# A change to a kernel

A Trainium2 kernel in raw Bass. Each change is traced through the code before it is run; then its result is given, and at the end why.

## The inputs

From the reference program:

~~~python
kernel_name = 'mk_prb_d1_jaxref_r4_d2ff12'
_drawn_inputs = setup_inputs
def setup_inputs(seed: int=0):
    np.random.seed(seed)
    _w = jnp.asarray
    def _L0_attn_setup():
        import jax, jax.numpy as jnp
        import numpy as np
        B, S, E, H = (2, 512, 256, 16)
        D = E // H
        NEG_INF = -1e+30
        def alibi_slopes(n_head):
            return jnp.asarray([2.0 ** (-8.0 * (i + 1) / n_head) for i in range(n_head)], dtype=jnp.float32)
        key = jax.random.key(seed)
        ks = jax.random.split(key, 5)
        scale = 0.02
        return {'x': jax.random.normal(ks[0], (B, S, E), dtype=jnp.float32), 'W_kqv': jax.random.normal(ks[1], (E, 3 * E), dtype=jnp.float32) * scale, 'b_kqv': jnp.zeros((3 * E,), dtype=jnp.float32), 'W_proj': jax.random.normal(ks[2], (E, E), dtype=jnp.float32) * scale, 'b_proj': jnp.zeros((E,), dtype=jnp.float32), 'slopes': alibi_slopes(H)}
    _L0_attn_in = _L0_attn_setup()
    def _L0_ffn_setup():
        import jax, jax.numpy as jnp
        import numpy as np
        key = jax.random.key(seed)
        k0, k1, k2, k3 = jax.random.split(key, 4)
        B, S, D, F, E = (8, 512, 256, 512, 8)
        x = jax.random.normal(k0, (B, S, D), dtype=jnp.float32)
        Wg = jax.random.normal(k1, (D, E), dtype=jnp.float32) * 0.02
        W1 = jax.random.normal(k2, (E, D, F), dtype=jnp.float32) * 0.02
        W2 = jax.random.normal(k3, (E, F, D), dtype=jnp.float32) * 0.02
        return {'x': x, 'Wg': Wg, 'W1': W1, 'W2': W2}
    _L0_ffn_in = _L0_ffn_setup()
    _d = {'L0_attn_x': _L0_attn_in['x'], 'L0_attn_W_kqv': _L0_attn_in['W_kqv'], 'L0_attn_b_kqv': _L0_attn_in['b_kqv'], 'L0_attn_W_proj': _L0_attn_in['W_proj'], 'L0_attn_b_proj': _L0_attn_in['b_proj'], 'L0_attn_slopes': _L0_attn_in['slopes'], 'L0_ffn_Wg': _L0_ffn_in['Wg'], 'L0_ffn_W1': _L0_ffn_in['W1'], 'L0_ffn_W2': _L0_ffn_in['W2']}
    _x0 = _d['L0_attn_x']
    _d['L0_attn_x'] = jax.random.normal(jax.random.fold_in(jax.random.key(seed), 1), (8, 512, 256), dtype=_x0.dtype)
    del _x0
    return _d
def setup_inputs(seed=0):
    import zlib
    import numpy as np
    out = dict(_drawn_inputs(seed))
    spreads = {'L0_attn_b_kqv': (0.0, 0.278), 'L0_attn_b_proj': (0.0, 0.1)}
    factors = {'L0_ffn_Wg': 4.0, 'L0_ffn_W1': 3.803, 'L0_ffn_W2': 3.721, 'L0_attn_slopes': 2.909}
    for name, (base, spread) in spreads.items():
        noise = np.random.default_rng([zlib.crc32(name.encode()), seed]).standard_normal(out[name].shape)
        drawn = base * np.exp(spread * noise) if base else spread * noise
        out[name] = jnp.asarray(drawn.astype(out[name].dtype))
    for name, factor in factors.items():
        out[name] = (out[name] * factor).astype(out[name].dtype)
    return out
~~~

## The kernel

This version passes the check below. Parts that the changes do not touch are left out, as marked.

~~~python
from contextlib import ExitStack
import concourse.bass as bass
from concourse import mybir
F32, F16, BF16 = mybir.dt.float32, mybir.dt.float16, mybir.dt.bfloat16
I32, U32 = mybir.dt.int32, mybir.dt.uint32
U8 = mybir.dt.uint8
ALU = mybir.AluOpType
ACT = mybir.ActivationFunctionType
AX = mybir.AxisListType.X
P = 128
B, S, E, H, D = 8, 512, 256, 16, 16
T = B * S
NT = T // P
TB = S // P
EC = E // P
X, FF = 8, 512
# ... lines 17 to 28 left out
HG = 4
NG = H // HG
# ... lines 31 to 39 left out
HALF = 64
R_DATA = 3
BLOCKS = 3
ROWS = BLOCKS * D
# ... lines 44 to 46 left out
FARS = HALF - R_FREE
FAR = -(-S // (FARS + 1))
MID = 256
VW = D + 1
ROW = 2 * E + 4
BITS = 30
ROUTED = 4
SCATTERS = [(5, 2), (5, 3), (6, 0), (6, 1), (6, 2), (6, 3), (7, 0), (7, 1)]
# ... lines 55 to 61 stand in the diff
NU = len(UNITS)
PARTS = [(e, (i,), ts) for i in range(2) for ts in ((0,), (1, 3)) for e in range(2)] + [(e, (0, 1), (2,)) for e in range(2)]
NSJ = len(PARTS)
SLOTS_ROW = NSJ * NG
LEAD = 10
EARLY_C = {1: 0, 3: 1}
EARLY = len(EARLY_C) + TB
# ... lines 69 to 75 stand in the diff
TOTAL_AT = {at_slot(n, u + 5): it for it, (n, u) in enumerate(STEPS)}
TAKE_AT = {at_slot(n, u + 6): it for it, (n, u) in enumerate(STEPS)}
assert 2 * len(STEPS) == BITS
UNITS_BY = lambda n, u: min((n * SLOTS_ROW + u + LEAD) // 2, NU * NG * (B - 1))
UNITS_AT = lambda n, u: range(UNITS_BY(n, u) if n + u else 0, UNITS_BY(n, u + 1))
TURN = SLOTS_ROW - LEAD + 1
PROJECT = {(2, 7): 0, (2, 9): 1, (3, 4): 2, (3, 7): 3}
RESIDUAL = {(2, 8): 0, (3, 0): 1, (3, 5): 2, (3, 8): 3}
PROJECT_LAST = {(2, 9): 0, (3, 1): 1, (3, 4): 2, (3, 6): 3}
# ... lines 85 to 92 stand in the diff
    qk_d = [nc.dram_tensor(f"{n}_parts", [B, 2, r, NP * S], F16, kind="Internal").ap() for n, r in (("k", ROWS), ("q", QROWS))]
    xa_d = nc.dram_tensor("x_plus_attention", [T, E], F32, kind="Internal").ap()
    ws_d = nc.dram_tensor("expert_parts", [X, P, 2, 2, 1024], F16, kind="Internal").ap()
    xs_d = nc.dram_tensor("sorted_rows", [TILES * P, ROW], F16, kind="Internal").ap()
    xs_words = xs_d.bitcast(I32)
    out_rows = out.rearrange("b s e -> (b s) e")
    xa_t = xa_d.rearrange("(b t p) e -> b p t e", p=P, t=TB)
    with ExitStack() as ctx:
        sb_at = {}
        def sb(name, shape, dt):
            sb_at[name] = -(-nc.sbuf_base // 32) * 32
            return ctx.enter_context(nc.sbuf_tensor(name, shape, dt))
        def sem(name):
            return ctx.enter_context(nc.semaphore(name))
        def sems(name, n=2):
            return [sem(f"{name}{i}") for i in range(n)]
        ps = ctx.enter_context(nc.psum_tensor("ps", [P, 8, 512], F32))
        bank = [ps[:, i, :] for i in range(8)]
        id16 = sb("id16", [P, P], F16)
        idf = sb("idf", [P, P], F32)
# ... lines 113 to 118 left out
        id64 = sb("id64", [P, HALF], BF16)
# ... lines 120 to 124 left out
        x_last = tables[:, 0:TB * E].rearrange("p (t e) -> p t e", t=TB)
        iot = sb("iot", [P, TILES * X], I32)
        w_h = sb("w_h", [P, EC, 3 * E + X], F16)
        w_l = sb("w_l", [P, EC, 3 * E + X], F16)
# ... lines 129 to 134 left out
        qs = sb("qs", [P, 2, NP, S], F16)
        w2_low = sb("w2_low", [P, X, 1024], F16)
        ks = sb("ks", [P, 2, NP, S], F16)
        pr_all = sb("pr_all", [P, 8, W_ALL], F32)
# ... lines 139 to 149 stand in the diff
        w_low = sb("w_low", [P, 2, 512], F16)
        lg = sb("lg", [P, NT, X], F32)
# ... lines 152 to 161 left out
        found = sb("found", [P, 1], I32)
# ... lines 163 to 169 left out
        pos = sb("pos", [P, NT], I32)
        ecmp = sb("ecmp", [P, TILES, X], F32)
# ... lines 172 to 183 stand in the diff
            n = n_bytes // 4
            v = flat[:, at[0]:at[0] + n]
# ... lines 186 to 189 left out
        xin = [cut(4096, F32, "p (t e) -> p t e", t=TB) for _ in range(3)]
        xn = cut(4096, F32, "p (t e) -> p t e", t=TB)
        xt = [cut(4096, F16, "p (a k n) -> p a k n", a=2, k=EC) for _ in range(2)]
        pt = [[cut(2048, F16, "p (s n) -> p s n", s=2) for _ in range(4)] for _ in range(2)]
# ... lines 194 to 196 left out
        token = sb("token", [P, 8, 2], I32)
        bst = sb("bst", [P, TB, 6], F32)
        mv = sb("mv", [P, TB, 2], F32)
        std = sb("std", [P, TB], F32)
        rstd = sb("rstd", [P, TB], F32)
# ... lines 202 to 214 left out
        const_made = sem("const_made")
        pool_step = sem("pool_step")
        w_in, b_in, sl_in, cst_in = sem("w_in"), sem("b_in"), sem("sl_in"), sem("cst_in")
        x0_high, wl_made = sem("x0_high"), sem("wl_made")
        dve_step = sem("dve_step")
        act_step = sem("act_step")
        w_split = sem("w_split")
        x_in, x_free = sems("x_in", 3), sem("x_free")
        stats = sem("stats")
        std_made = sem("std_made")
        xn_made, xw_made = sem("xn_made"), sem("xw_made")
        t_made, t_used = sem("t_made"), sem("t_used")
        qk_made, hi_made, lo_made = sem("qk_made"), sem("hi_made"), sem("lo_made")
        parts_out = [sems(f"parts_out{p}_", 4) for p in range(2)]
        v_made, v_used = sem("v_made"), sem("v_used")
        we_in, we_hi, we_lo, we_out = sems("we_in"), sem("we_hi"), sem("we_lo"), sems("we_out")
        sl_made, al_made, rows_in = sem("sl_made"), sem("al_made"), sems("rows_in", 3)
        lg_made, exp8, pr_made = sem("lg_made"), sem("exp8"), sem("pr_made")
        grp_in = [sems(f"grp_in{p}_", NG) for p in range(2)]
        xr_in, xa_out = sem("xr_in"), sem("xa_out")
# ... lines 235 to 241 stand in the diff
        masks_made = sem("masks_made")
        pos_made, scattered, list_init, w1_in, w2_in = sem("pos_made"), sems("scattered", X), sem("list_init"), sem("w1_in"), sem("w2_in")
        xs_in, xT_in, h_made, hg_made, hh_made, hl_made, o_made, ob_made = (
            sems("xs_in", SLOTS), sems("xT_in", SLOTS), sem("h_made"), sem("hg_made"), sem("hh_made"),
# ... lines 246 to 257 stand in the diff
        def after(eng, signal, value):
            if not isinstance(value, int) or value > 0:
                eng.wait_ge(signal, value)
        def wait_apart(eng, signal, value):
            eng.wait_ge(signal, value)
            eng.sem_inc(apart, 1)
        def score_bank(v):
# ... lines 265 to 270 stand in the diff
        def halves(st, rows):
            return [st[HALF * e + rows.start:HALF * e + rows.stop] for e in range(2)]
# ... lines 273 to 275 left out
        def shift_half(eng, n, e):
            for r in range(2):
                row = HALF * e + R_SHIFT + r
                eng.dma_start(qs[row:row + 1, n % 2].rearrange("p c (t q) -> p (c t) q", q=P),
                              cc[NP * TB * e:NP * TB * (e + 1), r, :]).then_inc(c_in[n % 2], 16)
        @block.sync
        def _(sp):
            sp.dma_start(xin[0], x_t[0]).then_inc(x_in[0], 16)
            sp.dma_start(wk_f[:, :, 0:3 * E], w_kqv.rearrange("(k p) c -> p k c", p=P)).then_inc(w_in, 16)
            sp.dma_start(wk_f[:, :, 3 * E:], wg.rearrange("(k p) c -> p k c", p=P)).then_inc(w_in, 16)
            for c in range(4):
                sp.dma_start(bqk[:, c:c + 1], b_kqv[c * P:(c + 1) * P].rearrange("(h d) -> d h", d=D),
                             allow_slow_non_contiguous=True).then_inc(b_in, 16)
            sp.dma_start(sl[0:3, 0, :], slopes.partition_broadcast(3)).then_inc(sl_in, 16)
            sp.dma_start(wp[:, :, :], w_proj.rearrange("(i p) n -> p i n", p=P)).then_inc(cst_in, 16)
# ... lines 291 to 293 left out
            def alibi_rows():
                sp.wait_ge(al_made, NP)
                for p in range(2):
                    sp.dma_start(qs[HALF:HALF + 3, p], qs[0:3, 1]).then_inc(rows_in[1], 16)
# ... lines 298 to 314 left out
            for n in range(B):
                if n == 1:
                    sp.wait_ge(const_made, 9)
                    sp.dma_start(qk_d[1][:, :, ROWS:QROWS, :].rearrange("b a r m -> (b a) (r m)"),
                                 empty[0:2 * B, 0:S][:, None, :].broadcast_to([2 * B, 2 * NP, S])).then_inc(zrows_in, 16)
# ... lines 320 to 337 left out
            def load_quarter(q):
                x_, a_, j = q // 2 % X, q // (2 * X), q % 2
                after(sp, we_lo, q - 1)
# ... lines 341 to 350 left out
                    sp.dma_start(ws_d[x_, :, part, a_, j * 512:(j + 1) * 512], wq_part[j][part]).then_inc(we_out[j], 16)
            def shift_rows(n):
# ... lines 353 to 366 stand in the diff
            sp.wait_ge(v_made, NT)
# ... lines 368 to 374 left out
            for n in range(B):
                for g in range(NG):
# ... lines 377 to 382 left out
                        shift_rows(n + 1)
# ... lines 384 to 398 stand in the diff
                        load_x(n)
# ... lines 400 to 407 stand in the diff
                        for j in range(2):
# ... lines 409 to 414 left out
            sp.wait_ge(y_made, NG * B - 1)
# ... lines 416 to 444 left out
        def _(pool):
            step = [0]
            def mark(ins):
                step[0] += 1
                ins.then_inc(pool_step, 1)
                pool.wait_ge(pool_step, step[0])
# ... lines 451 to 489 left out
            for p in range(2):
                pool.memset(vt[:, 4 * p:4 * p + 4].rearrange("p b t h w -> p (b t h) w")[:, :, D:VW], 1.0).then_inc(const_made, 1)
# ... lines 492 to 495 left out
            def empty_list(part):
                n_ = TILES // FILLS
                pool.dma_start(xs_words.rearrange("(s p) c -> p s c", p=P)[:, part * n_:(part + 1) * n_, :],
                               empty[:, :].bitcast(I32)[:, None, :].broadcast_to([P, n_, ROW // 2])).then_inc(list_init, 16)
# ... lines 500 to 526 left out
            def constant_rows(e):
                def constants(dst, src):
                    n = dst.shape[0]
                    pool.dma_start(dst, c_rows[src][:, None, :].broadcast_to([n, dst.shape[1], S])).then_inc(rows_in[0], 16)
                r0 = HALF * e
# ... lines 532 to 539 left out
            def slope_rows(e):
                for c in range(0, NP, 2):
                    pool.tensor_copy(qs[0:3, e, c:c + 2], sl[0:3, 6, :].rearrange("p (c e) -> p e c", e=2)[:, e, c:c + 2, None]
                                     .broadcast_to([3, 2, S])).then_inc(al_made, 1)
# ... lines 544 to 559 left out
            mark(pool.iota(xnp[:, :, 2 * E:2 * E + 2].bitcast(I32).rearrange("p t a -> p (t a)"), pattern=[[P, NT]], base=0,
# ... lines 561 to 571 left out
            def expert_low(q):
                j = q % 2
                pool.wait_ge(we_hi, q + 1)
# ... lines 575 to 587 stand in the diff
                else:
                    pool.wait_ge(x_last_in, 16)
                rows = xr[:, :, :] if n < B - 1 else x_last
                for t in range(TB):
                    last = pool.tensor_tensor(rows[:, t, :], rows[:, t, :], xb[:, :], ALU.add)
                last.then_inc(xr_made, 1)
            def scatter(t):
                pool.indirect_dma_start(out=xs_words, out_offset=bass.IndirectOffsetOnAxis(ap=pos[:, t:t + 1].bitcast(U32), axis=0),
                                        in_=xnp[:, t, :].bitcast(I32), in_offset=None).then_inc(scattered[t // PER_EXPERT], 16)
# ... lines 597 to 601 left out
            for n in range(B):
                for g in range(NG):
                    G = NG * n + g
                    hg = HG * (g % 2)
# ... lines 606 to 608 left out
                    for i in range(2):
                        pool.wait_ge(exp_made, NSJ * G + 4 * (i + 1))
                        h0 = hg + 2 * i
                        if n < MASKED:
                            for h in (h0, h0 + 1):
                                causal(pr_all[:, h, 0:2 * S].rearrange("p (t q) -> p t q", q=S)[:, :, 0:P], 2)
                            causal(pr_all[:, h0:h0 + 2, W_AT[3]:W_AT[3] + P], 2)
                        if i == 0 and n < X - 1:
                            expert_low(NQ * (n + 1) + g)
# ... lines 618 to 627 stand in the diff
                        pool.wait_ge(xb_made, 1)
                        add_bias(0)
                    elif n > 1 and g == 0:
# ... lines 631 to 647 left out
            pool.wait_ge(y_made, NG * B)
# ... lines 649 to 664 left out
        def _(act):
# ... lines 666 to 668 left out
            def take_rows(n):
                act.wait_ge(t_made, n + 1)
                after(act, v_made, 4 * (n - 1))
                act.activation(xt[n % 2][:, 0].rearrange("p k n -> p (k n)"), bank[0].bitcast(F16), ACT.Copy).then_inc(t_used, 1)
# ... lines 673 to 679 left out
            act.activation(xnp[:, 0:TB, 0:E], xn, ACT.Copy).then_inc(x0_high, 1)
            act.wait_ge(w_in, 32)
            for k in range(EC):
                act.activation(w_h[:, k, 0:2 * E].rearrange("p (c d h) -> p c d h", d=D, h=8),
                               wk_f[:, k, 0:2 * E].rearrange("p (c h d) -> p c d h", d=D, h=8),
                               ACT.Copy, scale=WQ).then_inc(w_split, 1)
            act.activation(w_h[:, :, 2 * E:], wk_f[:, :, 2 * E:], ACT.Copy, scale=WS).then_inc(w_split, 1)
# ... lines 687 to 689 left out
            act.activation(bqk[:, :], bqk[:, :], ACT.Copy, scale=WQ).then_inc(act_step, 1)
# ... lines 691 to 693 left out
            for n in range(B):
                def hi(c):
                    act.wait_ge(qk_made, 4 * n + c + 1)
                    after(act, parts_out[n % 2][c], 32 * (n // 2))
                    act.activation(pt[n % 2][c][:, 0, :], bank[2 + c], ACT.Identity, bias=bqk[:, c:c + 1]).then_inc(hi_made, 1)
# ... lines 699 to 707 left out
                for t in range(TB):
                    act.wait_ge(v_made, 4 * n + t + 1)
                    vb = bank[6 + t % 2]
                    act.activation(vt[:, n, t, :, 0:D], vb[:, 0:E].rearrange("p (h d) -> p h d", h=H), ACT.Copy, scale=1.0 / WS)
                    act.activation(lg[:, 4 * n + t, :], vb[:, E:E + X], ACT.Copy, scale=1.0 / WS).then_inc(v_used, 1)
            act.wait_ge(lg_made, 1)
            act.activation(pe8[:, :, :], lg[:, :, :], ACT.Exp).then_inc(exp8, 1)
            def expert_high(q):
                j = q % 2
                act.wait_ge(we_in[j], 16 * (q // 2 + 1))
                after(act, we_out[j], 32 * min(q // 2, X) + 16 * max(q // 2 - X, 0))
                act.activation(high_part(q), wq[j], ACT.Copy, scale=WS)
# ... lines 720 to 727 stand in the diff
                    shift_half(act, 0, 1)
                expert_high(q)
            for n in range(B):
                for g in range(NG):
                    G = NG * n + g
                    after(act, y_made, G - 1)
                    for k, (e, cs, ts) in enumerate(PARTS):
                        v = NSJ * G + k
                        src, c0, h0 = score_bank(v), W_AT[ts[0]], HG * (g % 2) + e + 2 * cs[0]
                        if len(cs) == 2:
                            src, dst = src.rearrange("p (c n) -> p c n", c=2), pr_all[:, h0:h0 + 3:2, c0:c0 + S // 2]
                        else:
# ... lines 740 to 756 stand in the diff
            def cross(s):
                q = s % HID
                act.wait_ge(h_made, s + 1)
                after(act, hl_made, s - HID + 1)
                act.activation(hg[:, q, :].rearrange("p (f n) -> p f n", f=FC), hidden(s)[:, :, 1, :],
                               ACT.Copy).then_inc(cross_out, 1)
            def gelu(s):
                q = s % HID
                act.wait_ge(h_summed, s + 1)
                act.activation(hg[:, q, :], hg[:, q, :], ACT.Gelu, scale=1.0 / WS).then_inc(hg_made, 1)
            def high(s):
                q = s % HID
                act.wait_ge(hg_made, s + 1)
                after(act, o_made, s - HID + 1)
                act.activation(hh[:, q, 0, :], hg[:, q, :], ACT.Copy).then_inc(hh_made, 1)
# ... lines 772 to 782 left out
        def _(dve):
            step = [0]
            def mark(ins):
                step[0] += 1
                ins.then_inc(dve_step, 1)
                dve.wait_ge(dve_step, step[0])
# ... lines 789 to 810 left out
            dve.tensor_tensor(xnp[:, 0:TB, E:2 * E], xn, xnp[:, 0:TB, 0:E], ALU.subtract).then_inc(xw_made, 1)
# ... lines 812 to 819 left out
            def take_low(n):
                dve.wait_ge(t_made, n + 1)
                after(dve, v_made, 4 * (n - 1))
                dve.tensor_copy(xt[n % 2][:, 1].rearrange("p k n -> p (k n)"), bank[1].bitcast(F16)).then_inc(t_used, 1)
            take_low(0)
            dve.wait_ge(w_split, 3)
            dve.scalar_tensor_tensor(out=w_l[:, :, 2 * E:], in0=wk_f[:, :, 2 * E:], scalar=WS, in1=w_h[:, :, 2 * E:],
                                     op0=ALU.mult, op1=ALU.subtract).then_inc(wl_made, 1)
# ... lines 828 to 875 left out
            bc = lambda ap: ap[:, :, None].broadcast_to([P, NT, X])
# ... lines 877 to 879 left out
            dve.memset(bank[6], 0.0).then_inc(y_zero, 1)
            dve.wait_ge(bias_made, 1)
            dve.tensor_tensor(xb[:, :], bank[7][:, 0:E], xb[:, :], ALU.add).then_inc(xb_made, 1)
            def make_shift(n1):
# ... lines 884 to 886 left out
                v = bank[7][0:HALF, 256:256 + P]
# ... lines 888 to 907 stand in the diff
                dve.tensor_tensor(xr[:, t, :], src, xr[:, t, :], ALU.add).then_inc(xadd_made, 1)
# ... lines 909 to 913 left out
            mark(dve.reciprocal(r32[:, 2, :], r32[:, 1, :]))
            mark(dve.tensor_tensor(pr[:, :, :].rearrange("p e t -> p t e"), pe8[:, :, :], bc(r32[:, 2, :]), ALU.mult))
            dve.sem_inc(pr_made, 1)
            def turn_back():
                dve.wait_ge(prt_made, 1)
                mark(dve.tensor_copy(prt, bank[7][:, 0:256]))
            def bisect_count(it):
                mark(dve.tensor_tensor(cand[:, :].bitcast(U32), thr[:, :].bitcast(U32).broadcast_to([P, 3]), bits[:, it, :],
# ... lines 922 to 998 left out
            def list_experts():
                dve.wait_ge(list_init, 16 * FILLS)
                TT(ecmp[:, :, :], r8[:, 4, :][:, None, :].broadcast_to([P, TILES, X]), sno[:, :, :], ALU.is_le)
                mark(dve.tensor_reduce(eidf[:, :], ecmp[:, :, :], AX, ALU.add))
            def pack_experts():
                mark(dve.tensor_scalar(eidf[:, :], eidf[:, :], float(X - 1), None, ALU.min))
                groups = lambda ap: ap.rearrange("p (a s) -> p a s", s=SLOTS)
                TT(groups(eidf[:, :]), groups(eidf[:, :]), place[:, None, :].broadcast_to([P, TILES // SLOTS, SLOTS]),
                   ALU.mult)
# ... lines 1008 to 1017 left out
            for n in range(B):
                for g in range(NG):
                    for k in range(NSJ):
                        u = NSJ * g + k
                        for m in UNITS_AT(n, u):
# ... lines 1023 to 1030 stand in the diff
                        if (n, g, k) == (0, 0, 1):
                            turn_back()
# ... lines 1033 to 1047 left out
            def combine(s, k, q):
                dve.wait_ge(o_made, s + 1)
                dve.wait_ge(xg_in[q], k * 16 + 16)
                after(dve, ob_out[q], k * 16)
# ... lines 1052 to 1059 stand in the diff
                v = x_last[:, 2 * j:2 * j + 2, :]
                dve.tensor_tensor(v, bank[7 - 2 * j].rearrange("p (t e) -> p t e", t=2), v, ALU.add).then_inc(xadd_made, 2)
# ... lines 1062 to 1071 left out
        def _(pe):
            pe.wait_ge(const_made, 3)
            def six(out, lhs, rhs):
                terms = [(0, 0), (0, 1), (1, 0)]
                for k in range(EC):
                    for j, (a_, b_) in enumerate(terms):
                        last = pe.matmul(out, lhs(a_, k), rhs(b_, k), start=(k == 0 and j == 0),
                                         stop=(k == EC - 1 and j == 2))
# ... lines 1080 to 1091 left out
            pe.wait_ge(wl_made, 4 * EC)
# ... lines 1093 to 1126 left out
            for n in range(B):
# ... lines 1128 to 1137 left out
                if n == 0:
                    pe.wait_ge(wl_made, 4 * EC + 1)
# ... lines 1140 to 1151 left out
            pe.wait_ge(y_zero, 1)
            def scores(n, g, k):
# ... lines 1154 to 1160 left out
                elif v >= V_LAST + len(LAST_BANKS):
                    pe.wait_ge(exp_made, v - len(LAST_BANKS) + 1)
                dst, c0 = score_bank(v), 0
                masked = n >= MASKED
                if masked:
                    apart_ = {0: 1, 1: 6, 2: 4}[ts[0]]
                    blocks = dst.rearrange("p (a n) -> p a n", n=HALF)
                    n_b = len(ts) * len(cs)
                    for h in range(2):
                        diag = blocks[:, h:h + apart_ * (n_b - 1) + 1:apart_, :]
                        pe.matmul(diag, late64[rows, h, :], id64[rows, None, :].broadcast_to([HALF, n_b, HALF]),
                                  start=(h == 0), stop=False, skip_group_check=True)
                for i in cs:
                    for t in ts:
                        w = S - t * P
                        last = pe.matmul(dst[:, c0:c0 + w], ks[rows, p, 2 * g + i, t * P:(t + 1) * P], qs[rows, p, 2 * g + i, t * P:S],
                                         start=not masked, stop=True, skip_group_check=True)
                        c0 += w
                last.then_inc(s_made, 1)
            def with_v(G, blocks):
                n, g = G // NG, G % NG
                for t in blocks:
                    if t == 0:
                        if n < MASKED:
# ... lines 1185 to 1205 stand in the diff
                    last.then_inc(pj_made, 1)
            def total(it):
                pe.wait_ge(cnt_made, it + 1)
                pe.matmul(bank[7][:, 384:387], own[:, :], cnt1[:, :], start=True, stop=True).then_inc(tot_made, 1)
            def over_limit():
                pe.wait_ge(cnt_made, BITS // 2 + 1)
                pe.matmul(bank[7][:, 384:384 + X], ones[:, :], cnt[:, :], start=True, stop=True).then_inc(tot_made, 1)
            def turn_chances():
                pe.wait_ge(pr_made, 1)
                v = pr[:, :, :].rearrange("p e t -> p (e t)").rearrange("p (m b) -> p m b", b=2)
                for b in range(2):
                    last = pe.transpose(bank[7][:, b * P:(b + 1) * P], v[:, :, b], idf[:, :])
                last.then_inc(prt_made, 1)
            def turn_limits():
                pe.wait_ge(thr_made, 1)
                pe.transpose(bank[7][:, 0:P], thr[:, 0:1].broadcast_to([P, P]), idf[:, :]).then_inc(prt_made, 1)
# ... lines 1222 to 1234 left out
            for n in range(B):
                for g in range(NG):
                    G = NG * n + g
                    for k in range(NSJ):
# ... lines 1239 to 1241 left out
                        if n > 0 and u == 0:
                            pe.wait_ge(c_made, n + 1)
                            after(pe, xadd_made, TB * (n - 1))
# ... lines 1245 to 1248 left out
                        if n < B - 1 and u == TURN:
                            after(pe, xadd_made, TB * n - 2)
# ... lines 1251 to 1259 left out
                            over_limit()
                        if (n, g, k) == (ROUTED, 0, 8):
# ... lines 1262 to 1270 stand in the diff
                            after(pe, xadd_made, TB * (n - 1) + t)
                            if g == 3 and n < B - 1:
# ... lines 1273 to 1275 left out
                            elif t == 0 and n < ROUTED:
                                pe.wait_ge(tot_read, len([a for a in STEPS if a < (n, 2 * NSJ)]))
                            project(n - 1, t, (0, 1), bank[7][:, 0:E])
# ... lines 1279 to 1286 left out
            def weights(bytes_, first, n):
                return bytes_[:, bass.ds(first, 2 * n)].bitcast(F16)
            def find_up(s):
                for f in range(FC):
                    for k in range(EC):
# ... lines 1292 to 1297 left out
            def up(s, e):
                q8 = s % SLOTS
                pe.wait_ge(xT_in[q8], s // SLOTS * 16 + 16)
                after(pe, h_summed, s - PAIRS + 1)
                for f in range(FC):
                    both, own_ = hidden(s)[:, f, :, :], hidden(s)[:, f, 0, :]
                    for k in range(EC):
                        hi, lo = (weights(w1_b, e * W1_STEP + w1_at(f, k, a_), P) for a_ in range(2))
                        pe.matmul(both, hi, xT[:, q8, k::EC, :], start=(k == 0), stop=(k == EC - 1), skip_group_check=True)
                        last = pe.matmul(own_, lo, xT[:, q8, k, :], start=False, stop=(k == EC - 1), skip_group_check=True)
                last.then_inc(h_made, 1)
            def down(s, e):
                q, out = s % HID, bank[OUT_BANKS[s % len(OUT_BANKS)]]
                pe.wait_ge(hl_made, s + 1)
                after(pe, ob_made, s - len(OUT_BANKS) + 1)
# ... lines 1313 to 1315 left out
                                         weights(w2_b[b_], e * W2_STEP + w2_at(f), E),
                                         start=(f == 0 and j == 0), stop=(f == FC - 1 and j == 2))
# ... lines 1318 to 1344 stand in the diff
            find_down(0)
            pe.wait_ge(we_hi, NQ * X)
# ... lines 1347 to 1372 left out
~~~

## The check

Each version is built for the chip and then run in the instruction-level simulator with its race detector on. The run must end, and the outputs must be finite and agree with the reference within bounds. A version can fail by a data race, a semaphore race, a deadlock, NaN or inf, wrong values, a read of memory that it has not written, or a refusal by the build. The simulator fills memory that was never written with NaN and refuses most reads of bytes that still belong to an earlier tile. The race detector takes semaphore waits and drains, with what follows from them, as order. Queue order serves between TensorE's matmuls and transposes, except in the row-tile case below; on another engine it does not order a compute instruction's write after an earlier compute instruction's read, whatever the distance. It also counts as data races, when nothing orders them, two engines on one PSUM bank and 32-partition quadrant, reads included; two matmuls from different row tiles of one tiling mode into one bank and quadrant; and two Pool instructions in which different Q7 cores both read or both write the same 16 partitions, the cores being counted from each operand's start partition. A wait on an engine's compute instruction covers its earlier compute instructions. Most reads of SBUF or PSUM bytes last written under another tensor's name are refused, padding included.

## Change 1, to the kernel above

~~~diff
--- before.py
+++ after.py
@@ -55,7 +55,6 @@
 PER_EXPERT = NT // X
 FILLS = 10
 FILLS_FIRST = 5
-TURNED = 5 * NG + 2
 HALVES = 3
 NO_TOKEN = 1 << 20
 UNITS = [((0, 3),), ((1, 3),), ((0, 2), (0, 0)), ((1, 2), (1, 0)), ((0, 1), (1, 1))]
@@ -69,7 +68,7 @@
 MASKED = 6
 SELECTS = 7
 V_LAST = SLOTS_ROW * (B - 1)
-LAST_BANKS = (4, 5, 0, 1, 2, 3)
+LAST_BANKS = (4, 5, 0, 1)
 STEPS = [(0, u) for u in (1, 8, 15, 22, 29, 36)] + [(n, u) for n in range(1, ROUTED) for u in (2, 8, 14)]
 at_slot = lambda n, u: (n + u // SLOTS_ROW, u % SLOTS_ROW // NSJ, u % NSJ)
 COUNT_AT = {at_slot(n, u): it for it, (n, u) in enumerate(STEPS)}
@@ -85,8 +84,21 @@
 RESIDUAL_LAST = {(3, 0): 0, (3, 3): 1, (3, 5): 2, (3, 8): 3}
 W_AT = (0, 512, 1024, 896)
 W_ALL = 1280
-PIECES_AT = {3: (0,), 6: (1, 2, 3)}
-PIECES_LAST = {5: (0,), 7: (1, 2, 3)}
+GROUPS = NG * B
+AWAY = GROUPS - 5
+def values_at():
+    pieces, copies, turns, scales, pairs, packs = ({} for _ in range(6))
+    for y in range(GROUPS - 1):
+        own_, next_ = NSJ * (y + 1), NSJ * (y + 2)
+        first, second, copy, turn, scale, pair, pack = {
+            GROUPS - 3: (4, 6, 8, 10, 10, 12, 13),
+            GROUPS - 2: (3, 5, 7, 9, 9, 0, 0)}.get(y, (6, 8, 10, 12, 13, 14, 15))
+        pieces[own_ + first], pieces[own_ + second] = (y, (0,)), (y, (1, 2, 3))
+        copies[own_ + copy], turns[own_ + turn], scales[own_ + scale] = y, y, y
+        if y % 2:
+            pairs[own_ + pair], packs[own_ + pack] = y // 2, y // 2
+    return pieces, copies, turns, scales, pairs, packs
+PIECES_AT, COPY_AT, TURN_AT, SCALE_AT, PAIR_AT, PACK_AT = values_at()
 NQ = 4
 def layer(nc, x, w_kqv, b_kqv, w_proj, b_proj, slopes, wg, w1, w2, out):
     x_t = x.rearrange("b (t p) e -> b p t e", p=P)
@@ -139,11 +151,10 @@
         vt = sb("vt", [P, B, TB, H, VW], F32)
         xnp = sb("xnp", [P, NT, ROW], F16)
         ysb = sb("ysb", [P, 2, S], F32)
-        yt = sb("yt", [P, S // 32, 32], F32)
         rec = sb("rec", [P, S // 32], F32)
-        rec_wide = sb("rec_wide", [P, S], F32)
-        yn_all = sb("yn", [P, 2 + HALVES, S], F32)
-        yn, yp = yn_all[:, 0:2], yn_all[:, 2:]
+        yqp = sb("yqp", [P, 1 + HALVES, S], F32)
+        yq = yqp[:, 0].rearrange("p (t a h d) -> p t a h d", t=TB, a=2, d=D)
+        yp = yqp[:, 1:]
         xr = sb("xr", [P, TB, E], F32)
         mx = sb("mx", [P, 2, 2, NP, TB], F32)
         cc = sb("cc", [HALF, 2, P], F16)
@@ -172,12 +183,11 @@
         eidf = sb("eidf", [P, TILES], F32)
         place = sb("place", [P, SLOTS], F32)
         codes = sb("codes", [P, TILES // SLOTS], I32)
-        posi = rec_wide[:, :].bitcast(I32)
-        wp_wide = rec_wide[:, :].rearrange("p (g n) -> p g n", g=2)
+        posi = ysb[:, 1, :].bitcast(I32)
         c_rows = ysb[:, 0, :].bitcast(F16)[:, 0:S]
         K_POS, K_ONES = slice(0, 3), slice(32, 34)
         K_FAR, Q_FAR = slice(64, 64 + FARS), slice(96, 96 + FARS)
-        wk_f = yn_all[:, :, :].rearrange("p a b -> p (a b)")[:, 0:EC * (3 * E + X)].rearrange("p (k c) -> p k c", k=EC)
+        wk_f = yqp[:, :, :].rearrange("p a b -> p (a b)")[:, 0:EC * (3 * E + X)].rearrange("p (k c) -> p k c", k=EC)
         flat = pr_all[:, :, :].rearrange("p a b -> p (a b)")
         at = [0]
         def cut(n_bytes, dt, pattern=None, **dims):
@@ -235,7 +245,8 @@
         sm_made, max_made = sem("sm_made"), sem("max_made")
         ct_made, c_made, c_in = sem("ct_made"), sem("c_made"), sems("c_in")
         s_made, exp_made, sel_made = sem("s_made"), sem("exp_made"), sem("sel_made")
-        y_zero, y_made, y_copied, y_normal = sem("y_zero"), sem("y_made"), sem("y_copied"), sem("y_normal")
+        y_zero, y_made, y_copied = sem("y_zero"), sem("y_made"), sem("y_copied")
+        y_turned, y_scaled, pair_made, yp_made, yp_last = sem("y_turned"), sem("y_scaled"), sem("pair_made"), sem("yp_made"), sem("yp_last")
         pj_made, xadd_made = sem("pj_made"), sem("xadd_made")
         cnt_made, tot_made = sem("cnt_made"), sem("tot_made")
         rt_dve, rt_pe = sem("rt_dve"), sem("rt_pe")
@@ -246,12 +257,11 @@
             sem("hl_made"), sem("o_made"), sem("ob_made"))
         cross_out, h_summed = sem("cross_out"), sem("h_summed")
         xg_in, ob_out = sems("xg_in", SLOTS), sems("ob_out", SLOTS)
-        rec_made = sem("rec_made")
         consts = sem("consts")
         apart = sem("apart")
         zrows_in, bias_made, xb_made = sem("zrows_in"), sem("bias_made"), sem("xb_made")
-        yp_in, xr_made = sems("yp_in", NG), sem("xr_made")
-        x_last_in, wide_zero, wide_in = sem("x_last_in"), sem("wide_zero"), sem("wide_in")
+        xr_made = sem("xr_made")
+        x_last_in = sem("x_last_in")
         marks_read, tot_read = sem("marks_read"), sem("tot_read")
         prt_made, thr_made = sem("prt_made"), sem("thr_made")
         block = ctx.enter_context(nc.Block(no_gpsimd_drain=True))
@@ -265,6 +275,10 @@
             if v < V_LAST:
                 return bank[4 + v % 2]
             return bank[LAST_BANKS[(v - V_LAST) % len(LAST_BANKS)]]
+        def y_bank(y):
+            return bank[6] if y < AWAY or y == GROUPS - 1 else bank[2]
+        def pair_bank(m):
+            return bank[4] if m == GROUPS // 2 - 1 else bank[6] if 2 * m + 1 < AWAY else bank[3]
         def hidden(s):
             b = HID_BANKS[s % PAIRS]
             return ps[:, b:b + 2, :].rearrange("p b (f j n) -> p (b f) j n", f=FC // 2, j=2)
@@ -353,14 +367,6 @@
                 sp.wait_ge(c_made, n + 1)
                 for e in range(2 if n else 1):
                     shift_half(sp, n, e)
-            def pack(G):
-                half, r0 = G // 2, HALF * (G % 2)
-                sp.wait_ge(y_normal, G + 1)
-                if half >= HALVES:
-                    sp.wait_ge(pj_made, TB * ((half - HALVES) // 2 + 1))
-                for j in range(HG):
-                    sp.dma_start(yp[r0 + D * j:r0 + D * (j + 1), half % HALVES, :], yn[32 * j:32 * j + D, G % 2, :]
-                                 ).then_inc(yp_in[G % NG], 16)
             def store_sum(n):
                 sp.wait_ge(xadd_made, TB * (n + 1))
                 sp.dma_start(xa_t[n], xr[:, :, :]).then_inc(xa_out, 16)
@@ -384,15 +390,6 @@
                     if (n, g) == (B - 2, 1):
                         sp.wait_ge(pos_made, 2)
                         sp.dma_start(x_last, x_t[B - 1]).then_inc(x_last_in, 16)
-                    if (n, g) == (B - 1, 0):
-                        sp.wait_ge(wide_zero, 1)
-                        for j in range(HG):
-                            sp.dma_start(wp_wide[32 * j:32 * j + D], w_proj.rearrange("(g j d) n -> j d g n", g=NG, j=HG)[j, :, 2:4, :]
-                                         ).then_inc(wide_in, 16)
-                    if (n, g) in ((B - 1, 2), (B - 1, 3)):
-                        pack(NG * n + g - 2)
-                    elif g == 3:
-                        pack(NG * n)
                     if g == 3 and 0 < n < B - 1:
                         store_sum(n - 1)
                         sp.wait_ge(xa_out, 16 * n)
@@ -400,8 +397,6 @@
                     if n < B - 2:
                         sp.wait_ge(s_made, NSJ * (NG * n + g + 1))
                         load_group(n + 2, g)
-                    if NG * n + g >= 2 and g != 2 and (n, g) != (B - 1, NG - 1):
-                        pack(NG * n + g - 2)
                     if (n, g) >= (ROUTED + 2, 0):
                         x_ = NG * (n - ROUTED - 2) + g
                         sp.wait_ge(scattered[x_], 16 * PER_EXPERT)
@@ -575,13 +570,6 @@
                 for half in (slice(0, 256), slice(256, 512)):
                     last = pool.tensor_tensor(wq_part[j][1][:, half], wq[j][:, half], high_part(q)[:, half], ALU.subtract)
                 last.then_inc(we_lo, 1)
-            def normalise(G):
-                pool.wait_ge(rec_made, G + 1)
-                if G >= 2:
-                    pool.wait_ge(yp_in[(G - 2) % NG], 16 * HG * ((G - 2) // NG + 1))
-                for half in (slice(0, S // 2), slice(S // 2, S)):
-                    last = pool.tensor_tensor(yn[:, G % 2, half], ysb[:, G % 2, half], rec_wide[:, half], ALU.mult)
-                last.then_inc(y_normal, 1)
             def add_bias(n):
                 if n < B - 1:
                     pool.wait_ge(xr_in, 16 * (n + 1))
@@ -618,10 +606,6 @@
                     if n < MASKED:
                         pool.wait_ge(exp_made, NSJ * (G + 1))
                         causal(pr_all[:, hg:hg + HG, W_AT[2]:W_AT[2] + P], HG)
-                    if 2 <= G < TURNED + 2:
-                        normalise(G - 2)
-                    if G == TURNED + 2:
-                        pool.memset(wp_wide, 0.0).then_inc(wide_zero, 1)
                     if (n, g) == (B - 1, 2):
                         add_bias(B - 1)
                     if n == 0 and g == 1:
@@ -720,8 +704,13 @@
                 act.activation(wq[j], wq[j], ACT.Copy, scale=WS).then_inc(we_hi, 1)
             def copy_y(G):
                 act.wait_ge(y_made, G + 1)
-                after(act, y_normal, G - 1)
+                after(act, y_turned, G - 1)
                 act.activation(ysb[:, G % 2, :], bank[6], ACT.Copy).then_inc(y_copied, 1)
+            def copy_pair(m, cols):
+                act.wait_ge(pair_made, m + 1)
+                if m >= HALVES:
+                    act.wait_ge(pj_made, TB * ((m - HALVES) // 2 + 1))
+                act.activation(yp[:, m % HALVES, cols], pair_bank(m)[:, cols], ACT.Copy).then_inc(yp_made, 1)
             for q in range(NQ):
                 if q == 2:
                     act.wait_ge(c_made, 1)
@@ -740,17 +729,20 @@
                             dst = pr_all[:, h0, c0:c0 + S]
                         act.wait_ge(s_made, v + 1)
                         act.activation(dst, src, ACT.Exp, scale=SCORE).then_inc(exp_made, 1)
-                        if k == (8 if n < B - 1 else 9) and G >= 1:
-                            copy_y(G - 1)
+                        if v in COPY_AT:
+                            copy_y(COPY_AT[v])
+                        if v in PACK_AT:
+                            copy_pair(PACK_AT[v], slice(0, S))
                         if (n, g, k) in ((B - 1, 0, 0), (B - 1, 3, 2)):
                             xs_ = slice(0, X - 1) if g == 0 else slice(X - 1, X)
                             for j in range(2):
                                 act.wait_ge(we_out[j], 32 * X + 16 * xs_.stop)
                             act.dma_start(w2_low[:, xs_], ws_d[xs_, :, 1, 1, :].rearrange("x p w -> p x w")).then_inc(w2_in, 16)
-                        if k == 5 and n < X - 1:
+                        if k == 7 and n < X - 1:
                             expert_high(NQ * (n + 1) + g)
             copy_y(NG * B - 1)
             act.activation(std[:, 0:1], epst[:, 0:1], ACT.Gelu).then_inc(act_step, 1)
+            copy_pair(GROUPS // 2 - 1, slice(0, S // 2))
             for j in range(2):
                 act.wait_ge(xadd_made, TB * (B - 1) + 2 * j + 2)
                 act.dma_start(xa_t[B - 1][:, 2 * j:2 * j + 2], x_last[:, 2 * j:2 * j + 2]).then_inc(xa_out, 16)
@@ -888,20 +880,15 @@
                 mark(dve.tensor_scalar(cc[:, 0, :], v, -1.0 / SHIFT, None, ALU.mult))
                 dve.scalar_tensor_tensor(out=cc[:, 1, :], in0=v, scalar=-1.0 / SHIFT, in1=cc[:, 0, :],
                                          op0=ALU.mult, op1=ALU.subtract).then_inc(c_made, 1)
-            def invert(G):
-                dve.wait_ge(y_copied, G + 1)
-                if G >= TURNED:
-                    dve.wait_ge(y_normal, G)
-                mark(dve.transpose(yt[:, :, :].rearrange("p b c -> p (b c)"), ysb[:, G % 2, :]))
-                mark(dve.reciprocal(rec[:, :], yt[:, :, D]))
-                if G >= TURNED:
-                    mark(dve.tensor_tensor(yt[:, :, 0:D], yt[:, :, 0:D], rec[:, :, None].broadcast_to([P, S // 32, D]), ALU.mult))
-                    dve.wait_ge(yp_in[(G - 2) % NG], 16 * HG * ((G - 2) // NG + 1))
-                    dve.transpose(yn[:, G % 2, :], yt[:, :, :].rearrange("p b c -> p (b c)")).then_inc(y_normal, 1)
-                    return
-                after(dve, y_normal, G)
-                dve.transpose(rec_wide[:, :], rec[:, :, None].broadcast_to([P, S // 32, 32])
-                              ).then_inc(rec_made, 1)
+            def scale(y):
+                dve.wait_ge(y_turned, y + 1)
+                v = y_bank(y).rearrange("p (a b) -> p a b", b=32)
+                mark(dve.reciprocal(rec[:, :], v[:, :, D]))
+                if y % 2 == 0:
+                    after(dve, pair_made, y // 2)
+                heads = v.rearrange("p (t h) b -> p t h b", t=TB)[:, :, :, 0:D]
+                dve.tensor_tensor(yq[:, :, y % 2], heads, rec[:, :].rearrange("p (t h) -> p t h", t=TB)[:, :, :, None]
+                                  .broadcast_to([P, TB, HG, D]), ALU.mult).then_inc(y_scaled, 1)
             def residual(n, t, src):
                 dve.wait_ge(xr_made, n + 1)
                 dve.wait_ge(pj_made, TB * n + t + 1)
@@ -1023,8 +1010,8 @@
                             row_max(1 + m // (NU * NG), m // NU % NG, m % NU)
                         if n < B - 1 and u == TURN + 1:
                             make_shift(n + 1)
-                        if k == 2 and NG * n + g >= 2:
-                            invert(NG * n + g - 2)
+                        if SLOTS_ROW * n + u in SCALE_AT:
+                            scale(SCALE_AT[SLOTS_ROW * n + u])
                         sums = RESIDUAL if n < B - 1 else RESIDUAL_LAST
                         if n > 0 and (g, k) in sums:
                             residual(n - 1, sums[g, k], bank[7][:, 0:E])
@@ -1052,8 +1039,9 @@
                 dve.scalar_tensor_tensor(out=ob[:, q, :], in0=bank[OUT_BANKS[q % len(OUT_BANKS)]][:, 0:E],
                                          scalar=token[:, q, 1:2].bitcast(F32), in1=xg[:, q, :],
                                          op0=ALU.mult, op1=ALU.add).then_inc(ob_made, 1)
-            invert(NG * B - 2)
-            invert(NG * B - 1)
+            scale(GROUPS - 1)
+            dve.wait_ge(pair_made, GROUPS // 2)
+            dve.tensor_copy(yp[:, (GROUPS // 2 - 1) % HALVES, S // 2:], pair_bank(GROUPS // 2 - 1)[:, S // 2:]).then_inc(yp_last, 1)
             dve.wait_ge(xr_made, B)
             for j in range(2):
                 dve.wait_ge(pj_made, TB * (B - 1) + 2 * j + 2)
@@ -1185,21 +1173,39 @@
                             pe.wait_ge(sel_made, SELECTS * (G + 1))
                         else:
                             pe.wait_ge(exp_made, NSJ * (G + 1))
-                        after(pe, y_copied, G)
+                        if G > AWAY:
+                            pe.wait_ge(y_copied, G)
+                        elif G % 2 == 0:
+                            after(pe, yp_made, G // 2)
+                        else:
+                            pe.wait_ge(y_scaled, G)
                     for h in range(HG):
                         last = pe.matmul(bank[6][32 * h:32 * h + VW, t * P:S], vt[:, n, t, g * HG + h, :],
                                          pr_all[:, HG * (g % 2) + h, W_AT[t]:W_AT[t] + S - t * P], start=(t == 0),
                                          stop=(t == TB - 1), skip_group_check=True)
                 if t == TB - 1:
                     last.then_inc(y_made, 1)
+            def turn_y(y):
+                pe.wait_ge(y_copied, y + 1)
+                after(pe, y_scaled, y)
+                for t in range(TB):
+                    last = pe.transpose(y_bank(y)[:, t * P:(t + 1) * P], ysb[:, y % 2, t * P:(t + 1) * P], idf[:, :])
+                last.then_inc(y_turned, 1)
+            def turn_pair(m):
+                pe.wait_ge(y_scaled, 2 * m + 2)
+                after(pe, yp_made, m)
+                for t in range(TB):
+                    last = pe.transpose(pair_bank(m)[:, t * P:(t + 1) * P], yqp[:, 0, t * P:(t + 1) * P], idf[:, :])
+                last.then_inc(pair_made, 1)
             def turn_max(n1):
                 pe.wait_ge(max_made, NU * NG * (n1 + 1))
                 pe.transpose(bank[7][0:HALF, 256:256 + P], mx[:, n1 % 2].rearrange("p e c t -> p (e c t)"),
                              idf[:, :]).then_inc(ct_made, 1)
             def project(n, t, halves_, dst, begin=True):
                 for i in halves_:
-                    for g in (2 * i, 2 * i + 1):
-                        pe.wait_ge(yp_in[g], 16 * HG * (n + 1))
+                    pe.wait_ge(yp_made, 2 * n + i + 1)
+                    if 2 * n + i == GROUPS // 2 - 1 and t >= TB // 2:
+                        pe.wait_ge(yp_last, 1)
                     last = pe.matmul(dst, yp[:, (2 * n + i) % HALVES, t * P:(t + 1) * P], wp[:, i, :], start=(begin and i == 0),
                                      stop=(i == 1), skip_group_check=True)
                 if halves_[-1] == 1:
@@ -1262,9 +1268,13 @@
                             count_marks(1)
                         if (n, g, k) == (ROUTED + 1, 0, 1):
                             count_marks(2)
-                        pieces = PIECES_AT if n < B - 1 else PIECES_LAST
-                        if k in pieces and G >= 1:
-                            with_v(G - 1, pieces[k])
+                        v = NSJ * G + k
+                        if v in PIECES_AT:
+                            with_v(*PIECES_AT[v])
+                        if v in TURN_AT:
+                            turn_y(TURN_AT[v])
+                        if v in PAIR_AT:
+                            turn_pair(PAIR_AT[v])
                         places = PROJECT if n < B - 1 else PROJECT_LAST
                         if (g, k) in places and n > 0:
                             t = places[g, k]
@@ -1318,27 +1328,21 @@
                 last.then_inc(o_made, 1)
             def last_dst(t):
                 return bank[7 - 2 * (t // 2)][:, t % 2 * E:(t % 2 + 1) * E]
-            def last_strip(G):
-                pe.wait_ge(y_normal, G + 1)
-                for t in range(TB):
-                    last = pe.matmul(last_dst(t), yn[:, G % 2, t * P:(t + 1) * P], wp_wide[:, G % 2, :],
-                                     start=(G < NG * B - 1 and t % 2 == 0), stop=(G == NG * B - 1), skip_group_check=True)
-                    if G == NG * B - 1:
-                        last.then_inc(pj_made, 1)
             pe.wait_ge(exp_made, NSJ * NG * B)
             pe.wait_ge(xadd_made, TB * (B - 1))
             e = [expert(code[s // SLOTS], s % SLOTS) for s in range(WORK)]
             find_up(0)
             with_v(NG * B - 1, range(TB))
-            pe.wait_ge(wide_in, 16 * HG)
-            last_strip(NG * B - 2)
             for t in range(TB):
-                project(B - 1, t, (0,), last_dst(t), begin=False)
+                project(B - 1, t, (0,), last_dst(t), begin=t % 2 == 0)
+            turn_y(GROUPS - 1)
             pe.wait_ge(w1_in, 16 * X)
-            last_strip(NG * B - 1)
             up(0, e[0])
             find_up(1)
+            turn_pair(GROUPS // 2 - 1)
             up(1, e[1])
+            for t in range(TB):
+                project(B - 1, t, (1,), last_dst(t))
             find_up(2)
             pe.wait_ge(y_copied, NG * B)
             up(2, e[2])
~~~

### Trace

1. Hunks in order:
 - `TURNED` removed; `LAST_BANKS` cut from six banks to (4, 5, 0, 1).
 - `PIECES_*` replaced by `values_at()` slot tables; `GROUPS`, `AWAY` new.
 - `yt`, `rec_wide`, `yn_all` removed; `yqp` [P, 4, 512] F32 with views `yq`, `yp`; `posi` moved to `ysb[:, 1]`, `wk_f` to `yqp`; `wp_wide` gone.
 - Semaphores `y_normal`, `rec_made`, `yp_in`, `wide_*` removed; `y_turned`, `y_scaled`, `pair_made`, `yp_made`, `yp_last` new.
 - `y_bank`, `pair_bank` new: banks 6, 2, 3, 4.
 - SP: `pack` and the `wp_wide` loads removed. Pool: `normalise` and a memset removed.
 - ACT: `copy_y` timed by `COPY_AT`, `copy_pair` new, `expert_high` at k 7, a half `copy_pair` in the tail.
 - DVE: `invert` replaced by `scale`; the tail gains a half copy into `yp`.
 - PE: new waits in `with_v`; `turn_y`, `turn_pair`; new `project` waits; the tail's `last_strip` replaced.

2. Constants. `PARTS` has 2*2*2 + 2 = 10 entries, so NSJ = 10, SLOTS_ROW = 40, V_LAST = 280, GROUPS = 32, AWAY = 27. For y = 0 the pieces fall at v = 16 and 18, copy 20, turn 22, scale 23. For y = 1: 26, 28, 30, 32, 33, pair 34, pack 35. For y = 29: 304, 306, 308, 310, 310, 312, 313. For y = 30: 313, 315, 317, 319, 319. No dictionary key repeats, and all lie below 320.

3. Does `values_at` lose a value? y runs 0 to 30; y = 31 is done in the tail, with `copy_y(NG * B - 1)`, `turn_y(GROUPS - 1)`, `scale(GROUPS - 1)`. Pairs m = 0 to 14 are in the tables, m = 15 in the tail. Every count is reached: `y_scaled` 32, `pair_made` 16, `yp_made` 16, `yp_last` 1.

4. Bank 6 in the ordinary regime. `with_v(1)` (odd) waits `y_scaled` 1, so DVE's read of y = 0 is over. `with_v(2)` waits `yp_made` 1, so ACT's read of pair 0 is over. `turn_y` waits `y_copied` y+1 before overwriting what ACT reads. `turn_pair` waits `y_scaled` 2m+2. So one engine holds bank 6 at a time.

5. The change of regime. G = 27 is not above AWAY and is odd: `y_scaled` 27 closes y = 26. G = 28 waits `y_copied` 28; the turn of 27 goes to bank 2 and pair 13 to bank 3. `turn_y(28)` has `after(pe, y_scaled, y)` = 28, which closes bank 2. Pair 14 in bank 3 waits `yp_made` 14. Are banks 2 and 3 free of earlier users? Scores no longer take them. Row maxima are issued up to v = 270, and `pe.wait_ge(c_made, n + 1)` at n = 7 follows DVE's `make_shift`, which comes after them.

6. SBUF reuse. `ysb[:, G % 2]`: `after(act, y_turned, G - 1)` puts the turn of G-2 before the overwrite. `rec`: `scale` waits `y_turned` y+1, and that turn waited `y_scaled` y, so the previous multiply's read of `rec` is finished; `mark` separates the reciprocal from the multiply. `yq`: an even y waits `pair_made` y/2, the turn that read the old pair. `yp`: for m = 3 ACT waits `pj_made` 4, for m = 14 it waits 24, the projections of the pair replaced. These orders hold.

7. Values. The turned tile has query on partitions and 32h + d in columns; column D holds the sum. `yq` is laid out (t, a, h, d), so block t of 128 columns turns to rows 64a + 16h + d, the rows `pack` produced before. Partitions 32h+17 to 32h+31 of bank 6 hold zeros or older finite values, which the F32 identity transpose carries to columns that `scale` does not read. Operand shapes [P, 4, 4, 16] agree, and only one tensor input of the multiply is in PSUM.

8. `posi` and `wk_f`. `wk_f` needs 2*776 = 1552 of 2048 words. Uses of `posi` are in left-out lines, so whether it meets a live `ysb[:, 1]` is not shown.

9. Slot waits against a hang. For y = 29: the pieces at 306 need exponentials of group 29, ACT copies at 308, PE turns at 310, DVE scales at 310, PE pairs at 312, ACT packs at 313. Each step waits on an earlier or equal slot of another engine. `project(6, 0, ...)` at v = 309 needs `yp_made` 14, packed at 295. No cycle is seen in printed lines.

10. Tail on PE: `project(B - 1, t, (0,), last_dst(t), begin=t % 2 == 0)`. t = 0 clears the bits of bank 7, and t = 1 overwrites its own columns where bits are clear; bank 5 likewise with t = 2 and 3. The Trainium skill's PSUM page gives that a matmul without the first flag overwrites on clear bits. The second half has i = 1, hence start False, and adds. Bank 5 is free by `exp_made` 320, bank 7 by `xadd_made` 28.

11. Tail pair, m = 15. `pair_bank(15)` satisfies `m == GROUPS // 2 - 1`, so it is bank 4. PE writes four blocks and increments `pair_made` to 16. ACT: `copy_pair(GROUPS // 2 - 1, slice(0, S // 2))` waits `pair_made` 16 and `pj_made` 28, then reads `pair_bank(15)[:, 0:256]` on 128 partitions. DVE: `dve.wait_ge(pair_made, GROUPS // 2)`, then `tensor_copy` reads `pair_bank(15)[:, 256:512]` on 128 partitions.

12. Are those two reads ordered? ACT signals `yp_made` 16, and in printed code only `project` on PE waits for it. DVE signals `yp_last`, waited for only by PE. DVE waits only `pair_made` before its copy; ACT waits nothing from DVE after `y_scaled` 32. So both become eligible on the same increment. `ps` is [P, 8, 512] F32, so bank 4 is one 2 KiB bank, and columns 0:256 and 256:512 are halves of the same bank in all four quadrants. The Trainium skill's PSUM page says that ScalarE and VectorE reads of one bank and quadrant collide even at disjoint columns. The check counts this, reads included. No line closes it.

13. Remaining places. The `project` waits for t = 2 and 3 include `yp_last`, so the matmul's SBUF reads are ordered. `up(1)` follows `turn_pair(15)`, which waited `yp_made` 15 and `y_scaled` 32, so banks 2, 3 and 6 have no reader from attention left. The destination banks of the experts are defined in left-out lines.

14. Weighing. The main loop's handshakes hold in the printed lines. The split evacuation of bank 4 between ACT and DVE is unordered on every schedule, at the very end of attention. The only other open point is `posi`, unseen. Forecast: the race detector reports a PSUM bank conflict on bank 4 between the ACT copy and the DVE copy.

Verdict before the run: it fails with a data race (chance of passing: 5 in 100).

### Result

The version failed with a data race.

~~~text
PsumBankConflict: PSUM bank conflict (core 0): Activation READ(ps) and the earlier DVE READ(ps) both use PSUM bank 4, partitions 0-31, and nothing orders them: the earlier instruction is DVE instruction #650 and engine Activation is only synchronized with DVE instructions through #649.
Prior Instruction I-4626 : DVE TensorCopy wait:S[pair_made]>=16 out=[dt.float32@yqp_set+768:[[2048, 128], [1, 256]]] in=[dt.float32@ps_set+2304:[[4096, 128], [1, 256]]]  update:S[yp_last]++1
Current Instruction I-3064 : ACT Activation wait:S[pj_made]>=28 out=[dt.float32@yqp_set+512:[[2048, 128], [1, 256]]] in=[dt.float32@ps_set+2048:[[4096, 128], [1, 256]], 0, 1, 0] func=ActivationFunctionType.Copy  update:S[yp_made]++1
~~~

## Trying a fix

Steps 11 and 12 found it: the ACT instruction waiting `pj_made` 28 and the DVE TensorCopy waiting `pair_made` 16 read the two halves of bank 4. DVE's #650 is that copy; ACT is synchronized only through #649. A repair must order one read after the other; `yp_made` 16 already marks ACT's end.

~~~diff
--- before.py
+++ after.py
@@ -1041,5 +1041,5 @@
                                          op0=ALU.mult, op1=ALU.add).then_inc(ob_made, 1)
             scale(GROUPS - 1)
-            dve.wait_ge(pair_made, GROUPS // 2)
+            dve.wait_ge(yp_made, GROUPS // 2)
             dve.tensor_copy(yp[:, (GROUPS // 2 - 1) % HALVES, S // 2:], pair_bank(GROUPS // 2 - 1)[:, S // 2:]).then_inc(yp_last, 1)
             dve.wait_ge(xr_made, B)
~~~

`yp_made` reaches 16 only when ACT has finished its half, and ACT itself waited for `pair_made` 16, so the DVE copy follows both the transposes and the ACT read. ACT's half needs nothing later from DVE than `y_scaled` 32, issued before the new wait, so no cycle arises. `project` still waits for `yp_last`. What remains is a fault hidden behind the first: values through `posi`, or expert banks in left-out lines. Chance of passing: 84 in 100.

The patched version passed the check.

The pass confirms the cause for the simulator, and ends the forecast's doubt there about `posi` and the expert banks; the patched version was not run on a chip. The patch cures the fault: ACT's read ends before DVE's begins. It gives up the overlap of the two copies. The try says that a repair must order one read after the other, which is too strong: the two halves could instead lie in different banks. Bank 6, for instance, has no reader from attention left after `y_scaled` 32. Whether the experts already use bank 6 by then is decided in left-out lines.

## Why change 1 failed

The rule is on the Trainium skill's PSUM page: two engines may not be on one bank and 32-partition quadrant together, reads and disjoint columns included. Before the change ACT's `copy_y` alone evacuated a group, and `pack` moved the values on within SBUF, so a group's tile in bank 6 had only one evacuating engine.

The results on a chip would be at risk whenever the reads overlap: the page measured ScalarE-read with VectorE-read raising `PSUM_COLLISION` and mostly returning wrong data. This kernel was not run on one.

The trace in hindsight. Step 12 decided it; step 11 supplied the waits.

One number is false. Step 5: "Row maxima are issued up to v = 270". The last non-empty `UNITS_AT` is at v = 269, where `UNITS_BY` goes from 139 to 140; at 270 the range is empty. Its conclusion is unaffected. Step 14 calls `posi` the only other open point, although step 13 had left the experts' banks open as well.

Steps 5, 8 and 13 touch left-out lines: the banks of the row maxima, the uses of `posi`, and the experts' banks. The patched version leaves all of these as they are and passed, which settles those doubts for the simulator, likewise the new handshakes of steps 4 to 6 and the slot waits of step 9. No second fault showed.

To carry over. When the evacuation of one PSUM tile is split between ScalarE and VectorE, check that the halves lie in different banks or different 32-partition quadrants, or that one engine waits for the other: disjoint columns of one bank do not separate them.
